# A change to a kernel

A Trainium2 kernel in Tile. Each change is traced through the code before it is run; then its result is given, and at the end why.

## The inputs

From the reference program:

~~~python
kernel_name = 'mk_seq_preln_d1_jaxref_r8_71c02e'
~~~

The reference program's inputs, by name, type and shape:

~~~text
L0_attn_x: float32 [2, 1024, 256]
L0_attn_q_kernel: float32 [256, 256]
L0_attn_k_kernel: float32 [256, 64]
L0_attn_v_kernel: float32 [256, 64]
L0_attn_out_kernel: float32 [256, 256]
L0_ffn_gate_w: float32 [60, 256]
L0_ffn_shared_gate_w: float32 [1, 256]
L0_ffn_w13: float32 [60, 352, 256]
L0_ffn_w2: float32 [60, 256, 176]
L0_ffn_se_gate_up_w: float32 [1408, 256]
L0_ffn_se_down_w: float32 [256, 704]
~~~

## The kernel

This version passes the check below. Parts that the changes do not touch are left out, as marked.

~~~python
from contextlib import ExitStack
import concourse.bass as bass
import concourse.tile as tile
from concourse import mybir
from concourse.masks import make_identity
from concourse._compat import with_exitstack
F32 = mybir.dt.float32
BF16 = mybir.dt.bfloat16
I32 = mybir.dt.int32
AF = mybir.ActivationFunctionType
ALU = mybir.AluOpType
AX = mybir.AxisListType
PSUM = bass.MemoryType.PSUM
P = 128
B, T, C = 2, 1024, 256
NT = B * T // P
TPB = T // P
NH, NKV, H = 16, 4, 16
G = NH // NKV
CC = C // P
QB = 512
NQ = T // QB
E, I = 60, 176
ISH = 704
NC2 = -(-ISH // P)
TOPK = 4
IB = I - P
W1C = 2 * P + 64 + IB
LN_EPS = 1e-5
RMS_EPS = 1e-6
FB = 512
RB = 4
CAPS = [208] * 6 + [192] * 4 + [176] * 8 + [160] * 10 + [144] * 8 + [128] * 24
CAP = max(CAPS)
SP = CAP // 2
ES = NT * P
OB = -(-(ES - min(CAPS)) // P)
SLT, TOK = C, C + TOPK
XA = 4
WA = 8
XR = C + 16
NEWTON = 3
PACE = mybir.DependencyInfo(mybir.DependencyClass.Sync, mybir.DependencyReason.SCHED_ONLY)
NONE = 1e6
# ... lines 45 to 60 left out
):
# ... lines 62 to 64 left out
    def pool(name, bufs, side="left", space=None):
        kw = {"side": side} if space is None else {"space": space}
        s = ExitStack()
        return s.enter_context(tc.tile_pool(name=name, bufs=bufs, reuse_waits="tile", **kw)), s
    const = ctx.enter_context(tc.tile_pool(name="const", bufs=1, side="left"))
    small = ctx.enter_context(tc.tile_pool(name="small", bufs=4, side="left"))
    wpool = ctx.enter_context(tc.tile_pool(name="wpool", bufs=WA, side="left"))
    acc = const.tile([P, NT, C], F32, name="acc")
    ident = const.tile([P, P], F32, name="ident")
    wgate_sb = const.tile([P, CC, E + 1], F32, name="wgate_sb")
    dram = ctx.enter_context(tc.tile_pool(name="dram", bufs=1, space=bass.MemoryType.DRAM))
    xg = dram.tile([E * ES + 2 * P, XR], F32, name="xg")
    yt = dram.tile([TOPK * NT * P, C], F32, name="yt")
    def row_stats(src, mv, i):
        st = small.tile([P, nc.vector.BN_STATS_DIM], F32, tag="st", name=f"st{i}")
        nc.vector.bn_stats(st, src)
        nc.vector.bn_aggr(mv, st)
    def rsqrt_of(dst, v):
        dims = list(v.shape)
        kind = "".join(str(n) for n in dims[1:])
        y = small.tile(dims, F32, tag=f"rs_y{kind}", name="rs_y")
        t = small.tile(dims, F32, tag=f"rs_t{kind}", name="rs_t")
# ... lines 87 to 95 left out
    share = const.tile([P, P], F32, name="share")
    nc.gpsimd.memset(share, 1.0 / C)
    tables = const.tile([P, 1], F32, name="tables")
    nc.scalar.activation(tables, share[:, 0:1], AF.Exp)
    make_identity(nc, ident)
    ends_of, ends_s = pool("ends", 1, "right")
    att, att_s = pool("att", 1, "right")
    pj, pj_s = pool("pj", 2, "right")
    xT_sb = pj.tile([P, CC, NT * P], F32, name="xT_sb", bufs=1)
    wqkv_sb = pj.tile([P, CC, NH * H + 2 * NKV * H], F32, name="wqkv_sb", bufs=1)
# ... lines 106 to 110 left out
    rope_sb = pj.tile([P, TPB, 2 * H], F32, name="rope_sb", bufs=1)
    nc.scalar.dma_start(rope_sb, rope)
    odd_sb = const.tile([P, 1], I32, name="odd_sb")
    nc.sync.dma_start(odd_sb, odd)
    wout_sb = ends_of.tile([P, G // 2, C], F32, name="wout_sb")
    nc.sync.dma_start(wout_sb, wout)
    nc.sync.dma_start(wgate_sb, wgate.rearrange("(c p) n -> p c n", p=P))
    tri_sb = const.tile([P, P], F32, name="tri_sb")
    nc.sync.dma_start(tri_sb, tri)
    for a, b in ((RB, TPB), (TPB, NT)):
        nc.sync.dma_start(
            xT_sb[:, :, a * P : b * P], xtr[:, a * P : b * P].rearrange("(c p) n -> p c n", p=P)
        )
        nc.sync.dma_start(acc[:, a:b, :], xt[:, a:b, :])
    kpad = [pj.tile([P, RB, H + NKV * 2 * H], F32, name=f"kpad{i}", bufs=1) for i in range(2)]
    vaug = att.tile([P, NT, NKV, 3 * H], F32, name="vaug")
# ... lines 127 to 129 left out
    void = pj.tile([SP, 2, XR], F32, name="void", bufs=1)
# ... lines 131 to 135 left out
    zero = pj.tile([P, 2, C], F32, name="zero", bufs=1)
# ... lines 137 to 140 left out
    base = const.tile([P, E], F32, name="base")
    slotid = const.tile([P, E, 2], F32, name="slotid")
    keyrow = const.tile([P, E], F32, name="keyrow")
    keycol = const.tile([E, 1], F32, name="keycol")
    down = const.tile([E, E], F32, name="down")
    expno = const.tile([E, P], F32, name="expno")
    slot1 = const.tile([P, 1], F32, name="slot1")
    rowno = const.tile([P, OB], F32, name="rowno")
    kplace = const.tile([P, TOPK], F32, name="kplace")
    tokno = const.tile([P, NT], F32, name="tokno")
# ... lines 151 to 168 left out
    tri_b = const.tile([P, P], BF16, name="tri_b")
    nc.gpsimd.tensor_copy(tri_b, tri_sb)
    ones_b = const.tile([P, P], BF16, name="ones_b")
    nc.gpsimd.memset(ones_b, 1.0)
    ones_f = const.tile([E, P], F32, name="ones_f")
    nc.gpsimd.memset(ones_f, 1.0)
    pad = const.tile([P, RB, 8 - TOPK], F32, name="pad")
    for f in range(8 - TOPK):
        nc.gpsimd.memset(pad[:, :, f : f + 1], -1.0 - f)
    took = const.tile([P, NT, E], BF16, name="took")
    before = const.tile([P, NT + 1, E], BF16, name="before")
    nc.gpsimd.memset(before[:, 0, :], 0.0)
    mv2 = const.tile([P, NT, 2], F32, name="mv2")
    rstd2 = const.tile([P, NT], F32, name="rstd2")
    sg = const.tile([P, NT], F32, name="sg")
    wk = const.tile([P, NT, TOPK], F32, name="wk")
    cnt = const.tile([P, E], F32, name="cnt")
    nblk = const.tile([1, E + 1], I32, name="nblk")
    over = const.tile([P, E], F32, name="over")
    cap0 = const.tile([1, E], I32, name="cap0")
    start = const.tile([P, E], F32, name="start")
    byrank = const.tile([1, E], I32, name="byrank")
    mv = const.tile([P, NT, 2], F32, name="mv")
    ss = const.tile([P, 3, NT], F32, name="ss")
    rqk = const.tile([P, 3, NT], F32, name="rqk")
    qk0, qk0_s = pool("qk0", 1, "left")
    qT = [(qk0, att)[b].tile([P, G // 2, T], F32, name=f"qT{b}") for b in range(B)]
    kT = [(qk0, att)[b].tile([P, 2, T], F32, name=f"kT{b}") for b in range(B)]
# ... lines 197 to 199 left out
    def bank(n, name):
        return ps_misc.tile([P, n], F32, tag="misc", name=name)
    def any_bank(n, name):
        return ps_sc.tile([P, 2 * QB], F32, tag="sc", name=name)[:, 0:n]
    def warm(n):
        to = bank(P, "warm")
        for _ in range(n):
            nc.tensor.matmul(to, lhsT=ident, rhs=ident, start=True, stop=True)
    def center(a, b):
        mean = any_bank(b - a, f"wmean{a}")
        for c in range(CC):
            nc.tensor.matmul(
                mean, lhsT=share, rhs=wqkv_sb[:, c, a:b], start=c == 0, stop=c == CC - 1
            )
        nc.vector.tensor_tensor(
            wqkv_sb[:, :, a:b],
            wqkv_sb[:, :, a:b],
            mean[:, None, :].to_broadcast([P, CC, b - a]),
            ALU.subtract,
        )
    HH = H // 2
    TURNS = ((0, HH, H), (HH, 0, H + HH))
    def project_to(to, i, c0, n):
        for c in range(CC):
            nc.tensor.matmul(
                to,
                lhsT=xT_sb[:, c, i * P : (i + 1) * P],
                rhs=wqkv_sb[:, c, c0 : c0 + n],
                start=c == 0,
                stop=c == CC - 1,
            )
    def variance(tiles):
        for i in tiles:
            row_stats(acc[:, i, :], mv[:, i, :], i)
        of = slice(tiles[0], tiles[-1] + 1)
        nc.vector.tensor_scalar_add(ss[:, 2, of], mv[:, of, 1], LN_EPS)
    def norm(tiles, a, n):
        of = slice(tiles[0], tiles[-1] + 1)
        v = small.tile([P, 3, RB], F32, tag="ms", name=f"ms{tiles[0]}_{a}")[:, 0:n]
        for s in range(n):
            if a + s == 2:
                nc.vector.tensor_copy(v[:, s], ss[:, 2, of])
            else:
                nc.vector.scalar_tensor_tensor(
                    v[:, s],
                    ss[:, 2, of],
                    (RMS_EPS, H * RMS_EPS)[a + s],
                    ss[:, a + s, of],
                    ALU.mult,
                    ALU.add,
                )
        rsqrt_of(rqk[:, a : a + n, of], v)
    def rope_of(tiles):
        return rope_sb[:, tiles[0] % TPB : tiles[0] % TPB + len(tiles), :]
    def key_tiles(n):
        kv = pj.tile([P, RB, 2, NKV, H], F32, tag="kv", bufs=1, name=f"kv{n}")
        k1 = pj.tile([P, RB, NKV, H], F32, tag="k1", bufs=1, name=f"k1_{n}")
        k2 = pj.tile([P, RB, NKV, H], F32, tag="k2", bufs=1, name=f"k2_{n}")
        return kv, k1, k2
    def turn_keys(tiles, uk, k1, k2):
        pos = rope_of(tiles)
        nc.vector.tensor_tensor(
            k1, uk, pos[:, :, None, 0:H].to_broadcast([P, RB, NKV, H]), ALU.mult
        )
        for to, fr, s0 in TURNS:
            nc.vector.tensor_tensor(
                k2[:, :, :, to : to + HH],
                uk[:, :, :, fr : fr + HH],
                pos[:, :, None, s0 : s0 + HH].to_broadcast([P, RB, NKV, HH]),
                ALU.mult,
            )
        pad = kpad[tiles[0] // RB % 2][:, :, H:].rearrange("p t (g w) -> p t g w", g=NKV)
        nc.vector.tensor_add(pad[:, :, :, 0:H], k1, k2)
    def values(tiles, kv):
        for k, i in enumerate(tiles):
            nc.vector.tensor_scalar_mul(
                vaug[:, i].rearrange("p g (w h) -> p g w h", w=3)[:, :, 0:3:2, :],
                kv[:, k, 1][:, :, None, :].to_broadcast([P, NKV, 2, H]),
                rqk[:, 2, i : i + 1],
            )
    def keys(tiles, jj, bank, copy):
        tp = bank(RB * P, f"ktp{tiles[0]}_{jj}").rearrange("p (t n) -> p t n", t=RB)
        for k in range(RB):
            nc.tensor.transpose(
                tp[:, k, :], kpad[tiles[0] // RB % 2][:, k, H - H * jj :][:, 0:P], ident
            )
        c0 = tiles[0] % TPB * P
        copy(
            kT[tiles[0] // TPB][:, jj, c0 : c0 + RB * P], tp.rearrange("p t n -> p (t n)")
        )
    def queries(i, n, q, bank, copy):
        tp = bank(n * (G // 2) * P, f"qtp{i}").rearrange("p (j t n) -> p j t n", j=G // 2, t=n)
        for t in range(n):
            for jp in range(G // 2):
                nc.tensor.transpose(tp[:, jp, t, :], q[:, t, jp * P : (jp + 1) * P], ident)
        c0 = i % TPB * P
        copy(
            qT[i // TPB][:, :, c0 : c0 + n * P], tp.rearrange("p j t n -> p j (t n)")
        )
    def heads(u):
        return u.rearrange("p t (n h) -> p t n h", h=H)
    def project_first():
        tiles = range(RB)
        pos = rope_of(tiles)
        two = [P, 2, NH, H]
        pq = {}
        for k in range(0, RB, 2):
            pq[k] = any_bank(2 * NH * H, f"pq{k}").rearrange("p (t n) -> p t n", t=2)
            for t in range(2):
                project_to(pq[k][:, t], k + t, 0, NH * H)
        variance(tiles)
        t2 = pj.tile([P, RB, NH * H], F32, tag="t2", bufs=1, name="t2_0")
        for k in range(0, RB, 2):
            for t in range(2):
                sq = pj.tile([P, NH * H], F32, tag="sq", bufs=1, name=f"sq{k + t}")
                nc.scalar.activation(
                    sq,
                    pq[k][:, t],
                    AF.Square,
                    scale=(NH * H) ** -0.5,
                    accum_out=ss[:, 0, k + t : k + t + 1],
                )
            of_k = pos[:, k : k + 2]
            q1 = pj.tile([P, 2, NH * H], F32, tag="q1", name=f"q1_{k}")
            nc.vector.tensor_tensor(
                heads(q1), heads(pq[k]), of_k[:, :, None, 0:H].to_broadcast(two), ALU.mult
            )
            for to, fr, s0 in TURNS:
                nc.vector.tensor_tensor(
                    heads(t2[:, k : k + 2])[:, :, :, to : to + HH],
                    heads(pq[k])[:, :, :, fr : fr + HH],
                    of_k[:, :, None, s0 : s0 + HH].to_broadcast([P, 2, NH, HH]),
                    ALU.mult,
                )
            (nc.vector if k else nc.gpsimd).tensor_tensor(
                t2[:, k : k + 2], q1, t2[:, k : k + 2], ALU.add
            )
        pk = any_bank(RB * 2 * NKV * H, "pk0").rearrange("p (t n) -> p t n", t=RB)
        for k in tiles:
            project_to(pk[:, k], k, NH * H, 2 * NKV * H)
        kv, k1, k2 = key_tiles(0)
        nc.scalar.copy(kv.rearrange("p t w g h -> p t (w g h)"), pk)
        for k in tiles:
            sq = pj.tile([P, NKV * H], F32, tag="sqk1", bufs=1, name=f"sqk{k}")
            nc.scalar.activation(
                sq,
                kv[:, k, 0].rearrange("p g h -> p (g h)"),
                AF.Square,
                scale=NKV**-0.5,
                accum_out=ss[:, 1, k : k + 1],
            )
        warm(11)
        turn_keys(tiles, kv[:, :, 0], k1, k2)
        keys(tiles, 0, any_bank, nc.scalar.copy)
        keys(tiles, 1, any_bank, nc.scalar.copy)
        warm(7)
        norm(tiles, 0, 3)
        for k in tiles:
            r = rqk[:, 0, k : k + 1]
            if k < 2:
                nc.vector.tensor_scalar_mul(t2[:, k], t2[:, k], r)
            else:
                nc.scalar.activation(t2[:, k], t2[:, k], AF.Copy, scale=r)
        for k in tiles:
            queries(k, 1, t2[:, k : k + 1], any_bank, (nc.vector.tensor_copy, nc.scalar.copy)[k % 2])
        values(tiles, kv)
    def project(tiles):
        copy = nc.vector.tensor_copy
        set_ = tiles[0] // RB
        of = slice(tiles[0], tiles[-1] + 1)
        b = tiles[0] // TPB
        if b == 1:
            for k in range(0, RB, 2):
                variance(tiles[k : k + 2])
                yield
        pk = bank(RB * 2 * NKV * H, f"pk{set_}").rearrange("p (t n) -> p t n", t=RB)
        for k, i in enumerate(tiles):
            project_to(pk[:, k], i, NH * H, 2 * NKV * H)
        kv, k1, k2 = key_tiles(set_)
        copy(kv.rearrange("p t w g h -> p t (w g h)"), pk)
        uk = kv[:, :, 0]
        of_k = uk.rearrange("p t g h -> p t (g h)")
        def square_keys():
            sq = pj.tile([P, RB, NKV * H], F32, tag="sqk", bufs=1, name=f"sqk{set_}")
            nc.vector.scalar_tensor_tensor(sq, of_k, 1.0 / NKV, of_k, ALU.mult, ALU.mult)
            nc.vector.tensor_reduce(ss[:, 1, of], sq, AX.X, ALU.add)
        if b == 0:
            turn_keys(tiles, uk, k1, k2)
            square_keys()
            variance(tiles)
        else:
            square_keys()
            yield
            norm(tiles, 1, 2)
            yield
            values(tiles, kv)
            nc.vector.tensor_tensor(
                of_k, of_k, rqk[:, 1, of, None].to_broadcast([P, RB, NKV * H]), ALU.mult
            )
            yield
            turn_keys(tiles, uk, k1, k2)
        yield
        for jj in range(2):
            keys(tiles, jj, bank, copy)
            if b == 0 and jj == 0:
                norm(tiles, 1, 2)
                values(tiles, kv)
            yield
        u = pj.tile([P, RB, NH * H], F32, tag="u", bufs=1, name=f"u{set_}")
        t2 = pj.tile([P, RB, NH * H], F32, tag="t2", bufs=1, name=f"t2_{set_}")
        pos = rope_of(tiles)
        for k in range(0, RB, 2):
            pq = bank(2 * NH * H, f"pq{tiles[k]}").rearrange("p (t n) -> p t n", t=2)
            for t in range(2):
                project_to(pq[:, t], tiles[k + t], 0, NH * H)
            copy(u[:, k : k + 2], pq)
            for t in (k, k + 1):
                sq = pj.tile([P, NH * H], F32, tag="sq", bufs=1, name=f"sq{tiles[t]}")
                nc.vector.scalar_tensor_tensor(
                    sq,
                    u[:, t],
                    1.0 / (NH * H),
                    u[:, t],
                    ALU.mult,
                    ALU.mult,
                    accum_out=ss[:, 0, tiles[t] : tiles[t] + 1],
                )
            for to, fr, s0 in TURNS:
                for t in (k, k + 1):
                    nc.gpsimd.tensor_tensor(
                        heads(t2[:, t : t + 1])[:, 0, :, to : to + HH],
                        heads(u[:, t : t + 1])[:, 0, :, fr : fr + HH],
                        pos[:, t, None, s0 : s0 + HH].to_broadcast([P, NH, HH]),
                        ALU.mult,
                    )
            yield
        norm(tiles, 0, 1)
        yield
        for k in range(0, RB, 2):
            for t in (k, k + 1):
                i = tiles[t]
                rq = rqk[:, 0, i : i + 1]
                q1 = pj.tile([P, 2, NH * H], F32, tag="q1", name=f"q1_{i}")[:, 0]
                q1 = q1.rearrange("p (n h) -> p n h", h=H)
                nc.vector.scalar_tensor_tensor(
                    q1,
                    heads(u[:, t : t + 1])[:, 0],
                    rq,
                    pos[:, t, None, 0:H].to_broadcast([P, NH, H]),
                    ALU.mult,
                    ALU.mult,
# ... lines 451 to 455 left out
            yield
            queries(tiles[k], 2, t2[:, k : k + 2], bank, copy)
            yield
    def scores(b, qb, jp, jj, s):
        t0, s0 = qb * QB, s * P
        scs = []
        for half in range(2):
            sc = ps_sc.tile([P, 2, QB], F32, tag="sc", name="sc")
            scs.append(sc)
            for gg in range(2):
                r = 32 * (2 * half + gg)
                nc.tensor.matmul(
                    sc[:, gg, :],
                    lhsT=kT[b][r : r + 32, jj, s0 : s0 + P],
                    rhs=qT[b][r : r + 32, jp, t0 : t0 + QB],
                    start=True,
                    stop=True,
                )
        es = []
        exps.clear()
        i = b * TPB + s
        for sc in scs:
            ex = att.tile([P, 2, QB], F32, tag="ex", bufs=4, name="ex")
            exps.append(
                nc.scalar.activation(ex, sc, AF.Exp, scale=rqk[:, 1, i : i + 1] if b == 0 else 1.0)
            )
            es.append(ex)
        return es
    SWAP = [(m + H) % 32 for m in range(32)]
    slow = []
    later = []
    exps = []
    weighs = []
    num = den = None
    def group_end(av, encT, jp, jj):
        nonlocal num, den
        if jj == 0:
            num = ends_of.tile([P, QB], F32, tag="num", bufs=2, name="num")
            den = ends_of.tile([P, QB], F32, tag="den", bufs=2, name="den")
            nc.vector.tensor_copy(num, av)
            slow.append(lambda d=den, n=num: nc.vector.stream_shuffle(d, n, SWAP))
            return
        while slow:
            slow.pop(0)()
        n, d = num, den
        den2 = ends_of.tile([P, QB], F32, tag="den2", bufs=1, name="den2")
        nc.vector.copy_predicated(n, odd_sb.to_broadcast([P, QB]), av)
        nc.vector.stream_shuffle(den2, av, SWAP)
        slow.append(lambda: nc.vector.copy_predicated(d, odd_sb.to_broadcast([P, QB]), den2))
        for c in range(0, QB, P):
            slow.append(lambda c=c: nc.vector.reciprocal(d[:, c : c + P], d[:, c : c + P]))
            if c // P % 2:
                h = slice(c - P, c + P)
                slow.append(lambda h=h: nc.vector.tensor_mul(encT[:, jp, h], n[:, h], d[:, h]))
    def out_step(i, t, encT):
        def step():
            po = bank(2 * C, f"po{i}").rearrange("p (t c) -> p t c", t=2)
            for k in range(2):
                for jp in range(G // 2):
                    nc.tensor.matmul(
                        po[:, k, :],
                        lhsT=encT[:, jp, (t + k) * P : (t + k + 1) * P],
                        rhs=wout_sb[:, jp, :],
                        start=jp == 0,
                        stop=jp == G // 2 - 1,
                    )
            nc.vector.tensor_add(acc[:, i : i + 2, :], po, acc[:, i : i + 2, :])
        return step
    scatters = []
    def route(n, tiles, gap, copy):
        nt = len(tiles)
        of_n = slice(tiles[0], tiles[-1] + 1)
        def rtile(tag, width, bufs=2):
            return rw.tile([P, RB, width], F32, tag=tag, bufs=bufs, name=f"{tag}{n}")[:, 0:nt, :]
        for k, i in enumerate(tiles):
            row_stats(acc[:, i, :], mv2[:, i, :], i)
            if k % 2:
                yield
        v = small.tile([P, nt], F32, tag="var2", name=f"var2_{n}")
# ... lines 535 to 551 left out
        for k in range(0, nt, 2):
            tp = bank(2 * CC * P, f"tp2_{tiles[k]}").rearrange("p (c t n) -> p c t n", c=CC, t=2)
            for t in range(2):
                for c in range(CC):
                    nc.tensor.transpose(
                        tp[:, c, t, :], xs[:, tiles[k + t], c * P : (c + 1) * P], ident
                    )
            copy(
                x2T[:, :, tiles[k] * P : (tiles[k] + 2) * P],
                tp.rearrange("p c t n -> p c (t n)"),
            )
            yield
        lp = bank(nt * 64, f"lg{n}").rearrange("p (t e) -> p t e", t=nt)
        for t, i in enumerate(tiles):
            for c in range(CC):
                nc.tensor.matmul(
# ... lines 568 to 574 left out
        nmx = small.tile([P, RB], F32, tag="nmx", name=f"nmx{n}")[:, 0:nt]
        nc.vector.tensor_reduce(nmx, lg[:, :, 0:E], AX.X, ALU.max)
        ex = rtile("rex", E)
        nc.vector.tensor_tensor(
            ex, lg[:, :, 0:E], nmx[:, :, None].to_broadcast([P, nt, E]), ALU.subtract
        )
        nc.scalar.activation(ex, ex, AF.Exp)
# ... lines 582 to 585 left out
        sm = small.tile([P, RB], F32, tag="sm", name=f"sm{n}")[:, 0:nt]
        nc.vector.tensor_reduce(sm, ex, AX.X, ALU.add)
        nc.vector.reciprocal(sm, sm)
        pr = rtile("pr", E + 4)
        nc.vector.tensor_mul(pr[:, :, 0:E], ex, sm[:, :, None].to_broadcast([P, nt, E]))
        nc.gpsimd.tensor_copy(pr[:, :, E : E + 4], pad[:, 0:nt, :])
        yield
# ... lines 593 to 609 left out
        yield
        pos = bank(nt * 64, f"pos{n}").rearrange("p (t e) -> p t e", t=nt)
        for t, i in enumerate(tiles):
            nc.tensor.matmul(
                pos[:, t, 0:E], lhsT=tri_b, rhs=took[:, i, :], start=True, stop=False
# ... lines 615 to 619 left out
        nc.vector.tensor_tensor(
            slot, pos[:, :, 0:E], base[:, None, :].to_broadcast([P, nt, E]), ALU.add
        )
        nc.vector.tensor_mul(slot, slot, mk)
        yield
        at = rtile("at", 8, 3)
        for t, i in enumerate(tiles):
            nc.vector.max(at[:, t, :], slot[:, t, :])
        a4 = at[:, :, 0:TOPK]
# ... lines 629 to 631 left out
        def send(t, k, behind_of):
            i = tiles[t]
            at_ = const.tile([P, 1], I32, name=f"idx{i}_{k}")
# ... lines 635 to 637 left out
            if behind_of is not None:
                tc.add_manual_dep(a.ins, behind_of.ins.name, PACE, reason="scatters by turns")
            s = nc.gpsimd.indirect_dma_start(
                out=xg[:, :],
                out_offset=bass.IndirectOffsetOnAxis(ap=at_, axis=0),
                in_=xs[:, i, :],
                in_offset=None,
                bounds_check=E * ES - 1,
                oob_is_err=False,
# ... lines 647 to 649 left out
            tc.add_to_no_dep_group("scatter", s.ins)
            scatters.append(s)
        for t in range(nt):
            for k in range(TOPK):
                later.append(lambda behind_of=None, t=t, k=k: send(t, k, behind_of))
        def weigh(t, i):
            hit = rw.tile([P, E], F32, tag="hit", name=f"hit{n}")
            for k in range(TOPK):
                nc.vector.scalar_tensor_tensor(
                    hit,
                    slot[:, t, :],
                    at[:, t, k : k + 1],
                    cw[:, t, :],
                    ALU.is_equal,
                    ALU.mult,
                    accum_out=wk[:, i, k : k + 1],
                )
        for t, i in enumerate(tiles):
            weighs.append(lambda t=t, i=i: weigh(t, i))
    key = {}
    def count(bank):
        tot = bank(E + 1, "tot")
        nc.tensor.matmul(
            tot[:, 0:E], lhsT=ones_b, rhs=before[:, NT, :], start=True, stop=True
# ... lines 674 to 686 left out
        ahead_of = rk.tile([E, E], F32, name="ahead_of")
        nc.vector.tensor_scalar(ahead_of, keyrow[0:E, :], keycol, 1.0, ALU.is_lt, ALU.mult)
        behind_it = rk.tile([E, 1], F32, name="behind_it")
        nc.vector.tensor_reduce(behind_it, ahead_of, AX.X, ALU.add)
        has = rk.tile([E, E], F32, name="has")
        nc.vector.tensor_scalar(has, down, behind_it, 1.0, ALU.is_equal, ALU.mult)
        key["ahead_of"], key["has"] = ahead_of, has
    def ranks(bank):
        who = bank(2 * E, "who")
        nc.tensor.matmul(who[:, 0:E], lhsT=expno, rhs=key["has"], start=True, stop=True)
        nc.tensor.matmul(
# ... lines 698 to 700 left out
        rank = rk.tile([P, E], F32, name="rank")
# ... lines 702 to 712 left out
        caps = rk.tile([P, E], F32, name="caps")
        nc.vector.memset(caps, float(min(CAPS)))
        for r in range(1, E):
            if CAPS[r] < CAPS[r - 1]:
                step = rk.tile([P, E], F32, name=f"step{r}")
# ... lines 718 to 725 left out
        more = rk.tile([1, E, OB], F32, name="more_b")
        nc.vector.tensor_tensor(
            more,
            over[0:1, :, None].to_broadcast([1, E, OB]),
            rowno[0:1, None, :].to_broadcast([1, E, OB]),
            ALU.is_gt,
        )
        blks = rk.tile([1, E + 1], F32, name="blks")
# ... lines 734 to 737 left out
    def shared(blocks, sw, ps_sg, ps_so):
        def ups(n, hs):
            for m in range(NC2):
                last = m == NC2 - 1
                ps = []
                for part in range(1 if last else 2):
                    p = ps_sg.tile([P, FB], F32, tag=f"sg{part}", name=f"sg{n}_{m}_{part}")
                    c0 = (2 * m + part) * P
                    for c in range(CC):
# ... lines 747 to 752 left out
                        )
                    ps.append(p)
                    if part == 0:
                        r = 64 if last else P
# ... lines 757 to 762 left out
        def downs(n, hs):
            for t in range(FB // P):
                i = n * (FB // P) + t
                po = ps_so.tile([P, C], F32, tag="so", name=f"so{i}")
                for m in range(NC2):
# ... lines 768 to 773 left out
                    )
                added.append(
                    nc.vector.scalar_tensor_tensor(
                        acc[:, i, :], po, sg[:, i : i + 1], acc[:, i, :], ALU.mult, ALU.add
                    )
                )
                yield
        ahead = None
        for n in blocks:
            hs = sw.tile([P, NC2, FB], F32, tag="hs", name=f"hs{n}")
            nc.gpsimd.memset(hs[64:P, NC2 - 1, :], 0.0)
            yield from ups(n, hs)
            if ahead is not None:
                yield from downs(*ahead)
            ahead = (n, hs)
        yield from downs(*ahead)
    def up(xT, w, h, n, ps_gu, name):
        ab = ps_gu.tile([P, 2, P * 2], F32, tag="gua", name=f"gua{name}")
        ps = {"ga": ab[:, 0, :], "ua": ab[:, 1, :]}
        ps["gub"] = ps_gu.tile([P, P * 2], F32, tag="gub", name=f"gub{name}")
# ... lines 794 to 807 left out
    def send_back(y, at):
        s = nc.gpsimd.indirect_dma_start(
            out=yt[:, :],
            out_offset=bass.IndirectOffsetOnAxis(ap=at, axis=0),
            in_=y,
            in_offset=None,
            bounds_check=TOPK * NT * P - 1,
            oob_is_err=False,
# ... lines 816 to 818 left out
        tc.add_to_no_dep_group("back", s.ins)
        scattered.append(s)
    def place(dst, rows, me):
        n = rows.shape[0]
        k0 = small.tile([n, 1], F32, tag="k0", name="k0")
        hit = small.tile([n, TOPK], F32, tag="wh", name="wh")
        nc.vector.scalar_tensor_tensor(
            hit, rows[:, SLT : SLT + TOPK], me, kplace[0:n, :], ALU.is_equal, ALU.mult,
            accum_out=k0,
        )
        nc.vector.tensor_add(dst, k0, rows[:, TOK : TOK + 1])
# ... lines 830 to 838 left out
    def expert_at(r):
        if r not in nos:
            nos[r] = nc.values_load(
                byrank[0:1, r : r + 1],
                engines=(mybir.EngineType.SP,),
                min_val=0,
                max_val=E - 1,
            )
        return nos[r]
    def bring(k):
        no = expert_at(turn_of[k])
        w = wpool.tile([P, CC * W1C + 2 * C], F32, tag="w", name=f"w{k}")
        nc.sync.dma_start(w, wexp[bass.ds(no, 1)].rearrange("o p c -> p (o c)"))
        ws.append(w)
    order = [
        (b, qb, jp, jj, s)
        for b in range(B)
        for qb in range(NQ)
        for jp in range(G // 2)
        for jj in range(2)
        for s in range(TPB)
    ]
    with tc.manual_schedule(engines={mybir.EngineType.PE}), ExitStack() as both:
        both.enter_context(
            tc.manual_schedule(
                engines={mybir.EngineType.Activation, mybir.EngineType.DVE, mybir.EngineType.Pool}
            )
        )
        warm(5)
        center(0, NH * H)
        center(NH * H, 3 * P)
        project_first()
        late = project(range(RB, TPB))
        R = len(order)
        RQ = R // (B * NQ)
        behind = [(0, late)]
        for k in (2, 3):
            behind.append((0, project(range(k * RB, (k + 1) * RB))))
        ends = []
        def fill(r):
            if ends and ends[0][0] <= r:
                ends.pop(0)[1]()
                return
            while behind and behind[0][0] <= r:
                try:
                    next(behind[0][1])
                    return
                except StopIteration:
                    behind.pop(0)
        encT = av = None
        ahead = scores(*order[0])
        for r, (b, qb, jp, jj, s) in enumerate(order):
            if r == R // B:
                for _, steps in behind:
                    assert next(steps, R) == R
                behind.clear()
                pj_s.close()
                qk0_s.close()
                fc, fc_s = pool("fc", 1, "left")
                xs = fc.tile([P, NT, XR], F32, name="xs")
                nc.gpsimd.memset(xs[:, :, C:XR], 0.0)
                x2T = fc.tile([P, CC, NT * P], F32, name="x2T")
                ws1_sb = fc.tile([P, CC, 2 * ISH], F32, name="ws1_sb")
                nc.sync.dma_start(ws1_sb, ws1.rearrange("(c p) n -> p c n", p=P))
                ws2_sb = fc.tile([P, NC2, C], F32, name="ws2_sb")
                nc.sync.dma_start(ws2_sb, ws2.rearrange("(c p) n -> p c n", p=P))
                rw, rw_s = pool("rw", 2, "left")
                for n in range(B * NQ - 1):
                    tiles = range(n * RB, (n + 1) * RB)
                    behind.append(
                        ((n + 1) * RQ + 8, route(n, tiles, 3, nc.vector.tensor_copy))
                    )
            es = ahead
            if r + 1 < R:
                ahead = scores(*order[r + 1])
            if r != 1 and s < TPB - 1:
                fill(r)
            if jp == 0 and jj == 0 and s == 0:
                encT = ends_of.tile(
                    [P, G // 2, QB], F32, tag="encT", bufs=1, name=f"encT{b}_{qb}"
                )
            if s == 0:
                av = ps_av.tile([P, QB], F32, tag="av", name=f"av{b}_{qb}_{jp}_{jj}")
            for g in range(NKV):
                nc.tensor.matmul(
                    av[32 * g : 32 * g + 32, :],
                    lhsT=vaug[:, b * TPB + s, g, H * jj : H * jj + 32],
                    rhs=es[g // 2][:, g % 2, :],
                    start=s == 0,
                    stop=s == TPB - 1,
                )
            if s == TPB - 1:
                group_end(av, encT, jp, jj)
                if jp == 1 and jj == 1:
                    for t in range(0, QB // P, 2):
                        i = (b * T + qb * QB) // P + t
                        ends.append((r + 9 if r + 1 < R else R + 2 + t, out_step(i, t, encT)))
            elif slow:
                slow.pop(0)()
            elif weighs:
                weighs.pop(0)()
            if later:
                later.pop(0)(exps[-1])
        for piece in slow:
            piece()
        slow.clear()
        ps_av_s.close()
        ps_sc_s.close()
# ... lines 947 to 949 left out
        def bank(n, name):
            turns[0] += 1
            of = (ps_misc, ps_m2)[turns[0] % 2]
            return of.tile([P, n], F32, tag="misc", name=name)
# ... lines 954 to 957 left out
        rest = [
            route(NT // RB - 1 + k, range(NT - RB + k * h, NT - RB + (k + 1) * h), 1, nc.scalar.copy)
            for k in range(2)
        ]
# ... lines 962 to 965 left out
        def order_experts():
            count(bank)
            yield
            steps = ranks(bank)
            next(steps)
            for k in range(WA):
                bring(k)
            yield
            yield from steps
# ... lines 975 to 979 left out
        half = len(blocks) // 2
        for r, _ in enumerate(shared(blocks[:half], sw, ps_sg, ps_so)):
            if ends:
                fill(R + r)
            for k, steps in enumerate(rest):
                if r >= 3 + 3 * k and next(steps, R) == R:
                    went[k] = True
            if all(went):
                next(ranked, None)
            for _ in range(1 if r < 2 * (2 * NC2 - 1) else 2):
                if later or weighs and r >= 12:
                    (later or weighs).pop(0)()
        assert not ends and all(went) and next(ranked, R) == R
        for piece in later + weighs:
            piece()
        sp_s.close()
        both.close()
        rk_s.close()
        for s in (ps_so_s, ps_sg_s, ps_m2_s, ps_misc_s, sw_s, rw_s, ends_s):
            s.close()
        eh, eh_s = pool("eh", 1, "right")
        hbuf = [eh.tile([P, 2, CAP], F32, name=f"hbuf{i}") for i in range(3)]
# ... lines 1002 to 1007 left out
        def tile_of(cap):
            return (cap // 2, 2) if cap > P else (cap, 1)
        def rows_of(r):
            rows, n = tile_of(CAPS[r])
            no = expert_at(r)
            xe = ew.tile([P, 2, XR], F32, tag="xe", bufs=XA + 3, name=f"xe{r}")[0:rows, 0:n, :]
            nc.sync.dma_start(
                xe, xg[bass.ds(no * ES, CAPS[r]), :].rearrange("(t p) c -> p t c", p=rows)
            )
            return xe
        def turned(r, xe):
            rows, n = tile_of(CAPS[r])
            tp = ps_x.tile([P, CC, CAP], F32, tag="tpe", name=f"tpe{r}")[:, :, 0 : CAPS[r]]
# ... lines 1021 to 1027 left out
            xT = ew.tile([P, CC, CAP], F32, tag="xT", name=f"xT{r}")[:, :, 0 : CAPS[r]]
            nc.vector.tensor_copy(xT, tp)
            return xT
        def second(r, w, h, xe):
            rows, n = tile_of(CAPS[r])
            dst = ew.tile([P, 2], I32, tag="dst", name=f"dst{r}")[0:rows, :]
            for t in range(n):
                place(dst[:, t : t + 1], xe[:, t, :], slotid[0:rows, r, t : t + 1])
            po = ps_y.tile([P, 2, C], F32, tag="ye", name=f"ye{r}")[0:rows, 0:n, :]
            ys = ew.tile([P, 2, C], F32, tag="ys", name=f"ys{r}")[0:rows, 0:n, :]
            for t in range(n):
                for k in range(2):
# ... lines 1040 to 1045 left out
                    )
            nc.scalar.copy(ys, po)
            for t in range(n):
                send_back(ys[:, t, :], dst[:, t : t + 1])
        with tc.manual_schedule(
            engines={mybir.EngineType.Activation, mybir.EngineType.DVE, mybir.EngineType.SP}
        ):
# ... lines 1053 to 1058 left out
            xTs[1] = turned(turn_of[1], xes[1])
            ahead = None
            for k, r in enumerate(turn_of):
                h = hbuf[k % 3]
                up(xTs.pop(k), ws[k], h, CAPS[r], ps_gu, f"{r}")
                last = (r, ws[k], h, xes.pop(k))
                if k + 2 < E:
                    xTs[k + 2] = turned(turn_of[k + 2], xes[k + 2])
                if ahead is not None:
                    second(*ahead)
                ahead = last
                if k + XA < E:
                    xes[k + XA] = rows_of(turn_of[k + XA])
                if 1 <= k and WA + k - 1 < E:
                    bring(WA + k - 1)
            second(*ahead)
    def over_block(e, j, c0, w):
        r0 = nc.snap(e * ES + c0 + j * P)
        xo = ew.tile([P, XR], F32, tag="xo", bufs=1, name="xo")
        nc.sync.dma_start(xo, xg[bass.ds(r0, P), :])
        ok = small.tile([P, 1], I32, tag="ok", name="ok")
        nc.vector.tensor_tensor(ok, rowno[:, bass.ds(j, 1)], over[:, bass.ds(e, 1)], ALU.is_lt)
        xz = ew.tile([P, XR], F32, tag="xz", bufs=1, name="xz")
        nc.gpsimd.memset(xz, 0.0)
        nc.gpsimd.memset(xz[:, TOK : TOK + 1], NONE)
        nc.vector.copy_predicated(xz, ok.to_broadcast([P, XR]), xo)
        me = small.tile([P, 1], F32, tag="me", name="me")
        nc.vector.tensor_add(me, rowno[:, bass.ds(j, 1)], start[:, bass.ds(e, 1)])
        dst = ew.tile([P, 1], I32, tag="dst", name="dst_o")
        place(dst, xz, me)
        tp = ps_x.tile([P, CC, P], F32, tag="tpe", name="tpe_o")
        for c in range(CC):
            nc.tensor.transpose(tp[:, c, :], xz[:, c * P : (c + 1) * P], ident)
        xT = ew.tile([P, CC, P], F32, tag="xT", name="xT_o")
        nc.scalar.copy(xT, tp)
        h = hbuf[0]
        up(xT, w, h, P, ps_gu, "_o")
        po = ps_y.tile([P, C], F32, tag="ye", name="ye_o")
# ... lines 1097 to 1104 left out
        ys = ew.tile([P, C], F32, tag="ys", name="ys_o")
# ... lines 1106 to 1108 left out
    with tc.If(most > 0):
        with tc.For_i(0, E) as e:
            n_e = nc.values_load(nblk[0:1, bass.ds(e, 1)], min_val=0, max_val=OB)
            with tc.If(n_e > 0):
                w = wpool.tile([P, CC * W1C + 2 * C], F32, tag="w", name="w_o")
# ... lines 1114 to 1125 left out
    def gather(i):
        got = gw.tile([P, TOPK, C], F32, tag="got", name=f"got{i}")
        rows = yt.rearrange("(k n p) c -> n p k c", k=TOPK, p=P)
        nc.sync.dma_start(got, rows[i])
        for k in range(TOPK):
            nc.vector.scalar_tensor_tensor(
                acc[:, i, :], got[:, k, :], wk[:, i, k : k + 1], acc[:, i, :], ALU.mult, ALU.add
            )
    with tc.manual_schedule(engines={mybir.EngineType.PE, mybir.EngineType.DVE}):
        todo = list(range(NT))
        for r, _ in enumerate(shared(blocks[half:], sw, ps_sg, ps_so)):
            if r >= 4 and todo and r % 3 != 2:
                i = todo.pop(0)
                gather(i)
                if i < TPB and i % 2:
                    nc.scalar.dma_start(ot[:, i - 1 : i + 1, :], acc[:, i - 1 : i + 1, :])
        for i in todo:
            gather(i)
    for i in range(TPB, NT):
        nc.sync.dma_start(ot[:, i, :], acc[:, i, :])
    for s in (ps_so_s, ps_sg_s, sw_s, gw_s, fc_s):
        s.close()
def _laid_out(inputs):
# ... lines 1149 to 1171 left out
    inv_freq = np.float32(1.0) / np.float32(10000.0) ** fraction
    angle = np.arange(T, dtype=np.float32)[:, None] * inv_freq[None, :]
    sin, cos = np.sin(angle), np.cos(angle)
    rope = np.concatenate([cos, cos, -sin, sin], 1).astype(np.float32)
    q = a["q_kernel"].reshape(C, NKV, G // 2, 2 * H).transpose(0, 2, 1, 3).reshape(C, NH * H)
    wout = a["out_kernel"].reshape(NKV, G // 2, 2 * H, C).transpose(0, 2, 1, 3)
    return {
        "x": a["x"],
        "xtr": a["x"].reshape(B * T, C).T,
# ... lines 1181 to 1185 left out
        "ws2": ws2,
        "rope": rope.reshape(TPB, P, 2 * H).transpose(1, 0, 2),
        "odd": (np.arange(P) // H % 2).astype(np.int32)[:, None],
        "tri": np.triu(np.ones((P, P), np.float32), 1),
    }
def kernel(**inputs):
# ... lines 1192 to 1196 left out
    for name, a in _laid_out(inputs).items():
        a = np.ascontiguousarray(a)
        arrays[f"in_{name}_dram"] = a
        args.append(
            nc.dram_tensor(
# ... lines 1202 to 1204 left out
    args.append(nc.dram_tensor("out_0_dram", (B, T, C), F32, kind="ExternalOutput").ap())
    with tile.TileContext(nc) as tc:
        attention_moe_kernel(tc, *args)
    r = run_bass_kernel_spmd(nc, [arrays], core_ids=[0])
    return r.results[0]["out_0_dram"]
~~~

## The check

Each version is built for the chip and then run in the instruction-level simulator with its race detector on. The run must end, and the outputs must be finite and agree with the reference within bounds. A version can fail by a data race, a semaphore race, a deadlock, NaN or inf, wrong values, a read of memory that it has not written, or a refusal by the build. The simulator fills memory that was never written with NaN and refuses most reads of bytes that still belong to an earlier tile. Tile gives a tile its slot at its first write; tiles of one tag take their slots in the order in which the code first writes them, while other ready work may be reordered; a deadlock over slots is found when the kernel is built.

## Change 1, to the kernel above

~~~diff
--- before.py
+++ after.py
@@ -252,10 +252,9 @@
     def rope_of(tiles):
         return rope_sb[:, tiles[0] % TPB : tiles[0] % TPB + len(tiles), :]
     def key_tiles(n):
-        kv = pj.tile([P, RB, 2, NKV, H], F32, tag="kv", bufs=1, name=f"kv{n}")
         k1 = pj.tile([P, RB, NKV, H], F32, tag="k1", bufs=1, name=f"k1_{n}")
         k2 = pj.tile([P, RB, NKV, H], F32, tag="k2", bufs=1, name=f"k2_{n}")
-        return kv, k1, k2
+        return k1, k2
     def turn_keys(tiles, uk, k1, k2):
         pos = rope_of(tiles)
         nc.vector.tensor_tensor(
@@ -337,7 +336,8 @@
         pk = any_bank(RB * 2 * NKV * H, "pk0").rearrange("p (t n) -> p t n", t=RB)
         for k in tiles:
             project_to(pk[:, k], k, NH * H, 2 * NKV * H)
-        kv, k1, k2 = key_tiles(0)
+        kv = pj.tile([P, RB, 2, NKV, H], F32, tag="kv", name="kv0")
+        k1, k2 = key_tiles(0)
         nc.scalar.copy(kv.rearrange("p t w g h -> p t (w g h)"), pk)
         for k in tiles:
             sq = pj.tile([P, NKV * H], F32, tag="sqk1", bufs=1, name=f"sqk{k}")
@@ -348,11 +348,23 @@
                 scale=NKV**-0.5,
                 accum_out=ss[:, 1, k : k + 1],
             )
-        warm(11)
-        turn_keys(tiles, kv[:, :, 0], k1, k2)
-        keys(tiles, 0, any_bank, nc.scalar.copy)
-        keys(tiles, 1, any_bank, nc.scalar.copy)
-        warm(7)
+        ahead = range(RB, TPB)
+        pk = bank(RB * 2 * NKV * H, "pk1").rearrange("p (t n) -> p t n", t=RB)
+        for k, i in enumerate(ahead):
+            project_to(pk[:, k], i, NH * H, 2 * NKV * H)
+        kv_a = pj.tile([P, RB, 2, NKV, H], F32, tag="kv", name="kv1")
+        nc.scalar.copy(kv_a.rearrange("p t w g h -> p t (w g h)"), pk)
+        u_a = pj.tile([P, RB, NH * H], F32, tag="u", bufs=1, name="u1")
+        pq_a = {}
+        for k, to in ((0, any_bank), (2, bank)):
+            pq_a[k] = to(2 * NH * H, f"pq{RB + k}").rearrange("p (t n) -> p t n", t=2)
+            for t in range(2):
+                project_to(pq_a[k][:, t], ahead[k + t], 0, NH * H)
+            if k == 0:
+                nc.scalar.copy(u_a[:, 0:2], pq_a[0])
+                turn_keys(tiles, kv[:, :, 0], k1, k2)
+                keys(tiles, 0, any_bank, nc.scalar.copy)
+                keys(tiles, 1, any_bank, nc.scalar.copy)
         norm(tiles, 0, 3)
         for k in tiles:
             r = rqk[:, 0, k : k + 1]
@@ -362,8 +374,10 @@
                 nc.scalar.activation(t2[:, k], t2[:, k], AF.Copy, scale=r)
         for k in tiles:
             queries(k, 1, t2[:, k : k + 1], any_bank, (nc.vector.tensor_copy, nc.scalar.copy)[k % 2])
+        nc.scalar.copy(u_a[:, 2:4], pq_a[2])
         values(tiles, kv)
-    def project(tiles):
+        return kv_a, u_a
+    def project(tiles, kv=None, u=None):
         copy = nc.vector.tensor_copy
         set_ = tiles[0] // RB
         of = slice(tiles[0], tiles[-1] + 1)
@@ -372,11 +386,13 @@
             for k in range(0, RB, 2):
                 variance(tiles[k : k + 2])
                 yield
-        pk = bank(RB * 2 * NKV * H, f"pk{set_}").rearrange("p (t n) -> p t n", t=RB)
-        for k, i in enumerate(tiles):
-            project_to(pk[:, k], i, NH * H, 2 * NKV * H)
-        kv, k1, k2 = key_tiles(set_)
-        copy(kv.rearrange("p t w g h -> p t (w g h)"), pk)
+        if kv is None:
+            pk = bank(RB * 2 * NKV * H, f"pk{set_}").rearrange("p (t n) -> p t n", t=RB)
+            for k, i in enumerate(tiles):
+                project_to(pk[:, k], i, NH * H, 2 * NKV * H)
+            kv = pj.tile([P, RB, 2, NKV, H], F32, tag="kv", name=f"kv{set_}")
+            copy(kv.rearrange("p t w g h -> p t (w g h)"), pk)
+        k1, k2 = key_tiles(set_)
         uk = kv[:, :, 0]
         of_k = uk.rearrange("p t g h -> p t (g h)")
         def square_keys():
@@ -405,14 +421,17 @@
                 norm(tiles, 1, 2)
                 values(tiles, kv)
             yield
-        u = pj.tile([P, RB, NH * H], F32, tag="u", bufs=1, name=f"u{set_}")
+        made = u is not None
+        if not made:
+            u = pj.tile([P, RB, NH * H], F32, tag="u", bufs=1, name=f"u{set_}")
         t2 = pj.tile([P, RB, NH * H], F32, tag="t2", bufs=1, name=f"t2_{set_}")
         pos = rope_of(tiles)
         for k in range(0, RB, 2):
-            pq = bank(2 * NH * H, f"pq{tiles[k]}").rearrange("p (t n) -> p t n", t=2)
-            for t in range(2):
-                project_to(pq[:, t], tiles[k + t], 0, NH * H)
-            copy(u[:, k : k + 2], pq)
+            if not made:
+                pq = bank(2 * NH * H, f"pq{tiles[k]}").rearrange("p (t n) -> p t n", t=2)
+                for t in range(2):
+                    project_to(pq[:, t], tiles[k + t], 0, NH * H)
+                copy(u[:, k : k + 2], pq)
             for t in (k, k + 1):
                 sq = pj.tile([P, NH * H], F32, tag="sq", bufs=1, name=f"sq{tiles[t]}")
                 nc.vector.scalar_tensor_tensor(
@@ -498,9 +517,13 @@
         while slow:
             slow.pop(0)()
         n, d = num, den
+        both = ends_of.tile([P, QB], F32, tag="both", bufs=1, name="both")
         den2 = ends_of.tile([P, QB], F32, tag="den2", bufs=1, name="den2")
-        nc.vector.copy_predicated(n, odd_sb.to_broadcast([P, QB]), av)
-        nc.vector.stream_shuffle(den2, av, SWAP)
+        nc.vector.tensor_copy(both, av)
+        def take():
+            nc.vector.copy_predicated(n, odd_sb.to_broadcast([P, QB]), both)
+            nc.vector.stream_shuffle(den2, both, SWAP)
+        slow.append(take)
         slow.append(lambda: nc.vector.copy_predicated(d, odd_sb.to_broadcast([P, QB]), den2))
         for c in range(0, QB, P):
             slow.append(lambda c=c: nc.vector.reciprocal(d[:, c : c + P], d[:, c : c + P]))
@@ -867,8 +890,7 @@
         warm(5)
         center(0, NH * H)
         center(NH * H, 3 * P)
-        project_first()
-        late = project(range(RB, TPB))
+        late = project(range(RB, TPB), *project_first())
         R = len(order)
         RQ = R // (B * NQ)
         behind = [(0, late)]
~~~

### Trace

1. The hunks in order.
 - `key_tiles` no longer makes `kv`.
 - `project_first` makes `kv0` itself, under tag "kv" without `bufs=1`, so the default 2 of `pj` applies.
 - Both `warm` calls go. Tiles 4..7 are projected early into `pk1` (misc), `pq4` (sc) and `pq6` (misc). ScalarE copies them to `kv_a` and `u_a`, which are returned.
 - `project` takes `kv` and `u`, and skips the work already done.
 - `group_end` copies `av` to a new SBUF tile `both`. The predicated copy and the shuffle become a deferred `take`.
 - `late` receives the results.

2. Names. Does `both` in `group_end` clobber the `ExitStack` named `both`? The function declares only `nonlocal num, den`, so the assignment is local and `take` closes over that local. In `project_first`, `bank` is free and still the first definition, because the later `def bank` runs after the main loop. `pk` is rebound only after `nc.scalar.copy(kv..., pk)` was issued. The generator's arguments are evaluated before it is made, so `project_first()` runs in full first.

3. Tag "kv": `kv0` takes slot 0, `kv1` slot 1, and `kv2` slot 0 again. The last reader of `kv0` is `values(tiles, kv)` at the end of `project_first`. `kv2` is written when `project(8..11)` starts, and `behind` runs its generators one after another. `kv3` follows set 1's `values` likewise. Tag "u" (1 slot): `u1` is written in `project_first` and read in set 1; `u2` comes in set 2, after it. `t2_1` is written after the queries read `t2_0`. No first write comes ahead of the release it needs.

4. PSUM slots. The buffer counts sit in left-out lines 197 to 199. Two `sc` slots at least are likely, since `scores` makes two `sc` tiles before either is read. First writes on "sc" in `project_first`: `pq0`, `pq2`, `pk0`, `pq4`, `ktp0_0`, `ktp0_1`, then the four query tiles. With two slots:
 - `pk0` needs the readers of `pq0` (squares, rope products).
 - `pq4` needs the readers of `pq2`.
 - `ktp0_0` needs the `kv0` copy.
 - `ktp0_1` needs `nc.scalar.copy(u_a[:, 0:2], pq_a[0])`, which ScalarE has before both key copies.

 On misc: `pk1`, then `pq6`. With one slot `pq6` waits for the `kv_a` copy, early on ScalarE. `pq6` stays held until `nc.scalar.copy(u_a[:, 2:4], pq_a[2])`, after the queries. Between them only sc tiles are asked for, so nothing waits on misc meanwhile. The ScalarE order is squares, `kv0`, key squares, `kv_a`, `u_a[0:2]`, two key copies, scalings, query copies, `u_a[2:4]`; each needs only earlier work. No cycle forms.

5. Data of the early projection. `ahead = range(4, 8)`; `project_to` reads `xT_sb[:, c, 512:1024]`, loaded by the first trip of the `(RB, TPB)` loop, and the `wqkv_sb` already centred. `pk1` is 4*128 = 512 floats, one bank; `pq` is 2*256 = 512, one bank. Each 128- or 256-column group runs start to stop before the next opens. The Trainium skill (PSUM) says that interleaved open groups in one bank are what loses sums; here none interleave. `u_a[:, 0:2]` and `u_a[:, 2:4]` together fill the four tiles that set 1 reads under `made`. ScalarE reads PSUM; GpSimd reads only the SBUF `u`.

6. Does set 1's timing still serve the scores? Its yields are unchanged. `fill(0)` turns the keys and `fill(2)` writes `kT` for jj=0, norms and values. Only then, at r=3, is `scores(order[4])` issued, reading s=4. The order holds.

7. The deferred list is the place to press. After a jj=1 end it now holds 8 pieces: take, predicated `d`, rec, rec, mul cols 0:256, rec, rec, mul cols 256:512. Steps with s=0..6 pop seven, so one is left over at s=7. Can `out_step` read `encT` before it is written? For an end at r=31: pops at r=32..38 reach the last reciprocal, and the first mul is at r=36. At r=39 `group_end` with jj=0 appends the shuffle behind the second mul. `ends` come due at r+9 = 40. At r=40 `fill` runs `out_step` with t=0, reading columns 0:256, written at r=36. Then `slow.pop(0)()` issues the second mul. At r=41 `out_step` with t=2 reads 256:512, issued at r=40. The margin is one step, but the order is right. The ends at r=63 and r=95 give 72/73 and 104/105 in the same way. At r=127 the `for piece in slow` loop finishes all eight before the due times R+2 and R+4.

8. Tiles under the leftover. At r=39 the new `num` goes to the other of two slots, while the second mul reads the old `n`, `d` captured locally. The new `den` is first written by the shuffle at r=41, after that mul. `both` and `den2` (one slot each) are read last by take and the predicated `d`, two pops in, far ahead of the next jj=1 end. Old `encT` is last read at r=41; the new one is first written by a mul after the jj=1 end at r=47.

9. Semantics of take. The shuffle of the unmixed `num` into `den` is popped before take is queued, so `d` sees the jj=0 values. `both` is a full copy of `av` made before the bank is let go. `copy_predicated` has an int32 mask and fp32 data, both SBUF at partition 0; `stream_shuffle` from SBUF is a form already used on `n`.

10. Fewer free pops for `weighs`: could a weigh be issued after its `slot` tile's successor and close a cycle? Parts of `route` are left out, so its step count is not known exactly. Per 16 steps the free pops fall from 6 to 5 (such as r=90..94, 106..110, 122..126), and each route adds 4 weighs. Five still cover four; the only pops lost are at r such as 105 and 121. The printed lines show no overtaking.

11. Space. Growth is 2048 bytes for the second kv and 2048 for `both`. In the projection phase:
 - `wpool` 8*4992 = 39936
 - const about 30144
 - small about 2816
 - ends 18432
 - att 45056
 - `pj` about 50048
 - qk0 16384

 That is about 202816 of about 212,800, leaving about 10 KB before any unseen tile. With fc 51200 in place of `pj` and qk0, about 25 KB remains for `rw`, which grows by nothing.

12. Weighing. No fault was found. The riskiest new access is the second `encT` mul, slipped by one pop past the old schedule; it is closed by `out_step` taking t=0 at r+9 and t=2 only at r+10, after the pop. Small residues are the weigh timing and unseen pool sizes. The forecast is that the version passes.

Verdict before the run: it passes the check (chance of passing: 88 in 100).

### Result

The version passed the check. It also gave the right result on a Trainium2 chip.

## Why change 1 passed

A near version read memory that it had not written, or went out of bounds:

~~~text
RuntimeError: Attempt to read data for sbuf tensor encT0_0_476 (id: 89) accessed memory that's uninitialized
~~~

From that version to this one:

~~~diff
--- before.py
+++ after.py
@@ -521,8 +521,8 @@
         den2 = ends_of.tile([P, QB], F32, tag="den2", bufs=1, name="den2")
         nc.vector.tensor_copy(both, av)
-        slow.append(
-            lambda: nc.vector.copy_predicated(n, odd_sb.to_broadcast([P, QB]), both)
-        )
-        slow.append(lambda: nc.vector.stream_shuffle(den2, both, SWAP))
+        def take():
+            nc.vector.copy_predicated(n, odd_sb.to_broadcast([P, QB]), both)
+            nc.vector.stream_shuffle(den2, both, SWAP)
+        slow.append(take)
         slow.append(lambda: nc.vector.copy_predicated(d, odd_sb.to_broadcast([P, QB]), den2))
         for c in range(0, QB, P):
~~~

The weakest place is `group_end`'s deferred list. After the jj=1 end at r=31, `slow.append(take)` makes eight pieces, because `take` bundles the predicated copy of `n` with the shuffle into `den2`. Pops at r=32 to 38 use seven. At r=39 `group_end` runs instead of a pop, and at r=40 the loop calls `fill(r)` first (`out_step`, t=0, columns 0:256, written at r=36) and then pops the second `tensor_mul`. So columns 256:512 exist before `out_step` with t=2 runs at r=41.

The near version appends those two instructions separately: nine pieces. Two are left over after r=38: r=40 pops the last reciprocal, and r=41 calls `fill` before popping the second mul. `out_step` with t=2 then reads columns 256:512 for jp=1 before any write. The message names `encT0_0`, the first such tile; the reader is likely the `po` matmul, which the message does not name.

The rule is in the code: pieces pop one per step, `fill` runs before the pop, and the ends fall due at `r + 9`. The message shows the penalty. The kernel before the change queued seven pieces, which finished at r=38.

The early projections also hold: `kv_a` and `u_a` are filled in `project_first` before `project` reads them.

The trace in hindsight. The forecast was right. Step 7 decided it: eight pieces, seven pops, the second mul at r=40 and its reader at r=41 all recount, and the near version's failure confirms that the margin is exactly one step. The byte totals of step 11 that can be formed from printed tiles (39936, 30144, 2816, 18432, 45056, 50048, 16384, 51200) recount too. Step 4 rested on the left-out slot counts of the PSUM pools, step 10 on left-out parts of `route`, and step 11 on left-out tiles of `rw`. The pass settles for the checker the doubts about slot cycles, space and the timing of `weighs`; the separate chip run gave the right result.

To carry over. When a change adds pieces to a list that a loop pops one per step, count pieces against pops up to the step where the consumer is issued, skipped steps included, and check whether the consumer runs before or after the pop in that step.
